# A change to a kernel

A Trainium2 kernel in Tile for eight cores. Each change is traced through the code before it is run; then its result is given, and at the end why.

## The inputs

From the reference program:

~~~python
kernel_name = 'mk_seq_preln_d1_jaxref_r8_396c38'
~~~

The reference program's inputs, by name, type and shape, before any split over the cores:

~~~text
L0_attn_hidden_states: bfloat16 [8, 256, 128]
L0_attn_gate_w: bfloat16 [128, 8]
L0_attn_ln_w: bfloat16 [8, 128]
L0_attn_w_up: bfloat16 [8, 128, 512]
L0_attn_conv_w: bfloat16 [8, 256, 4]
L0_attn_conv_b: bfloat16 [8, 256]
L0_attn_q_w: bfloat16 [8, 64, 4, 4]
L0_attn_k_w: bfloat16 [8, 64, 4, 4]
L0_attn_v_w: bfloat16 [8, 64, 4, 4]
L0_attn_ig_w: bfloat16 [8, 768, 4]
L0_attn_ig_b: bfloat16 [8, 4]
L0_attn_fg_w: bfloat16 [8, 768, 4]
L0_attn_fg_b: bfloat16 [8, 4]
L0_attn_on_w: bfloat16 [8, 256]
L0_attn_skip_w: bfloat16 [8, 256]
L0_attn_w_down: bfloat16 [8, 256, 128]
L0_ffn_router_w: bfloat16 [8, 128]
L0_ffn_w_gate: bfloat16 [8, 128, 256]
L0_ffn_w_up: bfloat16 [8, 128, 256]
L0_ffn_w_down: bfloat16 [8, 256, 128]
~~~

## The kernel

This version passes the check below.

~~~python
import numpy as np
import ml_dtypes
from concourse import mybir
DT = mybir.dt
BF = DT.bfloat16
F16 = DT.float16
F32 = DT.float32
AF = mybir.ActivationFunctionType
OP = mybir.AluOpType
AX = mybir.AxisListType
ET = mybir.EngineType
C, CF = 96, 112
LNEXP, SILU = "natural_log_exp_and_others", "silu_and_others"
PIECES = 4
def input_shard_spec():
    cores = ("core_a", "core_b", "hbm")
    own = {"q_w": 4, "k_w": 4, "v_w": 4, "ig_w": 3, "skip_w": 2, "on_w": 2, "w_down": 3}
    spec = {f"L0_attn_{k}": (cores,) + (None,) * (n - 1) for k, n in own.items()}
    spec["L0_attn_hidden_states"] = (cores, None, None)
    return spec
def _consts():
    p = np.arange(128)
    ident = np.eye(128)
    tri = (p[:, None] <= p[None, :]).astype(float)
    iota2 = np.broadcast_to(np.repeat(np.arange(1, 129), 2)[None, :], (128, 256)).astype(float)
    mask4 = (p[:, None] // 4 == p[None, :] // 4).astype(float)
    cent = np.eye(128) - (p[:, None] // 64 == p[None, :] // 64) / 64.0
    allc = np.concatenate([ident, tri, iota2, mask4, cent], 1)
    n = np.arange(32)
    rep = (n[:, None] == p[None, :] // 4).astype(float)
    reps = np.concatenate([rep] + [rep * (p[None, :] % 4 == b) for b in range(4)], 1)
    sel = np.zeros((32, 8, 256))
    for e in range(8):
        for h in range(4):
            sel[4 * e + h, e, h * 64:(h + 1) * 64] = 1
    bf = ml_dtypes.bfloat16
    return allc.astype(bf), reps.astype(bf), sel.reshape(32, 2048).astype(bf)
def kernel(tc, ins, outs):
    nc = tc.nc
    pe, act, dve, gp = nc.tensor, nc.scalar, nc.vector, nc.gpsimd
    g = {k[3:]: v for k, v in ins.items()}
    x_in = g["attn_hidden_states"]
    out = outs[0]
    allc, reps, sel = _consts()
    c_dram = nc.inline_tensor(allc, name="c_all")
    r_dram = nc.inline_tensor(reps, name="c_rep")
    s_dram = nc.inline_tensor(sel, name="c_sel")
    def bc(ap, shape):
        return ap.to_broadcast(shape)
    with tc.sbuf_pool(name="w", bufs=1) as wp, \
            tc.psum_pool(name="ps", bufs=1) as pp, tc.psum_pool(name="pacc", bufs=1) as pa, \
            nc.allow_non_contiguous_dma(reason="layouts"), \
            nc.allow_low_precision(reason="16-bit operands"), \
            tc.manual_schedule():
        def W(name, shape, dt=BF):
            return wp.tile(shape, dt, name=name, tag=name)
        turn = [0]
        def PS(dt=F32, n=512, b=None):
            if b is None:
                b = turn[0] % 6
                turn[0] += 1
            return pp.tile([128, n], dt, name=f"ps{b}", tag=f"ps{b}")
        def load(name, shape, src, eng=None, dst=None):
            t = W(name, shape)
            (eng or nc.sync).dma_start(out=t[:] if dst is None else dst(t), in_=src)
            return t
        act.preload_act_table_set(SILU)
        x = load("x", [128, 2, 128], x_in[0].rearrange("(p t) d -> p t d", t=2))
        cst = load("cst", [128, 256], c_dram[:, 0:256])
        gate = load("gate", [128, 8], g["attn_gate_w"][:, :])
        rp = load("rp", [32, 640], r_dram[:, :])
        nat = W("nat", [32, 6, 16])
        for i, nm in ((2, "v"), (1, "k"), (0, "q")):
            nc.sync.dma_start(out=nat[:, 2 * i:2 * i + 2], in_=g[f"attn_{nm}_w"].rearrange("e (f n) o b -> n (e f) (o b)", f=2))
        wup = W("wup", [128, 8, 512])
        wup_src = g["attn_w_up"].rearrange("e d c -> d e c")
        def load_up(i):
            nc.sync.dma_start(out=wup[:, 2 * i:2 * i + 2, :], in_=wup_src[:, 2 * i:2 * i + 2, :])
        cst2 = load("cst2", [128, 512], c_dram[:, 256:768])
        nig = load("nig", [32, 6, 16], g["attn_ig_w"].rearrange("e (c n o) h -> n (e c) (o h)", c=6, o=4))
        load_up(0)
        load_up(1)
        load_up(2)
        load_up(3)
        sko = W("sko", [128, 2, 2])
        nc.sync.dma_start(out=sko[:, 0, :], in_=g["attn_skip_w"].rearrange("e (f p) -> p (e f)", f=2))
        nc.sync.dma_start(out=sko[:, 1, :], in_=g["attn_on_w"].rearrange("e (f p) -> p (e f)", f=2))
        wdn = load("wdn", [128, 2, 128], g["attn_w_down"].rearrange("e (f p) d -> p (e f) d", f=2))
        cw_n = W("cw_n", [16, 512])
        ln_n = W("ln_n", [8, 128])
        cb_n = W("cb_n", [16, 128])
        gp.dma_start(out=ln_n[:], in_=g["attn_ln_w"][:, :])
        gp.dma_start(out=cw_n[:], in_=g["attn_conv_w"].rearrange("e (f p) k -> (e f) (p k)", f=2))
        gp.dma_start(out=cb_n[:], in_=g["attn_conv_b"].rearrange("e (f p) -> (e f) p", f=2))
        igb_n = load("igb_n", [32, 1], g["attn_ig_b"].rearrange("e (h o) -> (e h) o", o=1))
        rw_n = load("rw_n", [8, 128], g["ffn_router_w"][:, :])
        ident, tri = cst[:, 0:128], cst[:, 128:256]
        iota2, mask4, cent = cst2[:, 0:256], cst2[:, 256:384], cst2[:, 384:512]
        ones = W("ones", [128, 512])
        dve.memset(ones[:], 1.0)
        lns = W("lns", [32, 1], F32)
        dve.memset(lns[:], float(-28.0 * np.log(2.0)))
        mh = W("mh", [128, 1], F32)
        dve.memset(mh[:], -0.5)
        zl = W("zl", [128, 128])
        gp.memset(zl[:], 0.0)
        fbank = [pa.tile([128, 512], F32, name="fill", tag="fill")]
        def fill(n, cols=512):
            fillb = fbank[0]
            for _ in range(n):
                pe.matmul(fillb[:, 0:cols], lhsT=ones[:, 0:128], rhs=ones[:, 0:cols], start=True, stop=True)
        fill(5)
        def ln_stats(src, tag):
            st = W("st" + tag, [128, 2, 6], F32)
            mv = W("mv" + tag, [128, 2, 2], F32)
            for t in range(2):
                dve.bn_stats(st[:, t, :], src[:, t, :])
            for t in range(2):
                dve.bn_aggr(mv[:, t, :], st[:, t, :])
            return mv
        def route(lps, tag):
            l3 = lps[:, 0:16].rearrange("p (t e) -> p t e", t=2)
            mx = W("mx" + tag, [128, 2, 8], F32)
            mk = W("mk" + tag, [128, 2, 8])
            for t in range(2):
                dve.max(mx[:, t, :], lps[:, 8 * t:8 * t + 8])
            dve.tensor_tensor(mk[:], l3, bc(mx[:, :, 1:2], [128, 2, 8]), OP.is_ge)
            cps = PS()
            pe.matmul(cps[:, 0:8], lhsT=tri, rhs=mk[:, 0, :], start=True, stop=True)
            pe.matmul(cps[:, 8:16], lhsT=tri, rhs=mk[:, 1, :], start=True, stop=False)
            pe.matmul(cps[:, 8:16], lhsT=ones[:, 0:128], rhs=mk[:, 0, :], start=False, stop=True)
            return l3, mx, mk, W("pm" + tag, [128, 2, 8]), cps
        def slot_of(pm, cps, mk):
            dve.tensor_tensor(pm[:].rearrange("p t e -> p (t e)"), cps[:, 0:16], mk[:].rearrange("p t e -> p (t e)"), OP.mult)
        def count_over(mk, cap, tag, b=None):
            cps = PS(b=b)
            pe.matmul(cps[:, 0:8], lhsT=ones[:, 0:128], rhs=mk[:, 0, :], start=True, stop=False)
            pe.matmul(cps[:, 0:8], lhsT=ones[:, 0:128], rhs=mk[:, 1, :], start=False, stop=True)
            m = W("cm" + tag, [128, 8], F32)
            dve.max(m[:], cps[:, 0:8])
            o = W("co" + tag, [1, 1], F32)
            dve.tensor_scalar(o[:], m[0:1, 0:1], -float(cap), None, OP.add)
            return o
        def onehot(P, pm, q, cap):
            dve.tensor_tensor(P[:, q],
                              bc(iota2[:, 0:2 * cap].rearrange("p (c e) -> p c e", e=2).unsqueeze(1), [128, 2, cap, 2]),
                              bc(pm[:, :, 2 * q:2 * q + 2].unsqueeze(2), [128, 2, cap, 2]), OP.is_equal)
        def gather(P, xn_, q, cap, b=None):
            gps = PS(b=b)
            for t in range(2):
                pe.matmul(gps[:, 0:2 * cap], lhsT=xn_[:, t, :], rhs=P[:, q, t].rearrange("p c e -> p (c e)"),
                          start=(t == 0), stop=(t == 1))
            return gps[:, 0:2 * cap].rearrange("p (c e) -> p e c", e=2)
        def weigh_p(Pw, P, w_, cap, q, eng):
            for t in range(2):
                eng.tensor_tensor(Pw[:, q, t], P[:, q, t], bc(w_[:, t, 2 * q:2 * q + 2].unsqueeze(1), [128, cap, 2]), OP.mult)
        def make_pt(Pw, PT, cap, q, on_act=True, b=None):
            tp = PS(BF, 1024, b)
            for e in range(2):
                for t in range(2):
                    i = 2 * e + t
                    pe.transpose(tp[0:cap, 128 * i:128 * i + 128], Pw[:, q, t, :, e], ident)
            (act.copy if on_act else dve.tensor_copy)(PT[0:cap, 2 * q:2 * q + 2].rearrange("p e t k -> p (e t k)"), tp[0:cap, 0:512])
        def scatter_begin():
            ops = pa.tile([128, 512], F32, name="acc", tag="acc")
            pe.matmul(ops[:, 0:256], lhsT=zl[:], rhs=ones[:, 0:256], start=True, stop=True)
            return ops
        def scatter(ops, PT, y, cap, q):
            for t in range(2):
                for e in (2 * q, 2 * q + 1):
                    pe.matmul(ops[:, 128 * t:128 * t + 128], lhsT=PT[0:cap, e, t, :], rhs=y[0:cap, e, :],
                              start=False, stop=True, skip_group_check=True)
        natv = nat[:].rearrange("n s (o b) -> n s o b", o=4)
        par = W("par", [128, 40], F32)
        lnw, cw, cb = par[:, 0:8], par[:, 8:24], par[:, 24:40]
        T = W("T", [128, 6, 4])
        Rv = W("Rv", [128, 2, 4])
        m4 = bc(mask4.rearrange("p (n b) -> p n b", b=4).unsqueeze(1), [128, 2, 32, 4])
        BDV = W("BDV", [128, 2, 128])
        my_m = W("my_m", [128, 256], F16)
        my_v = W("my_v", [128, 272])
        my_l = W("my_l", [128, 512])
        own_ps = pa.tile([128, 512], F32, name="acc", tag="acc")
        par_ps = PS(BF, 1024, 4)
        Tq, Rv_, Kx = own_ps[:, 0:24], own_ps[:, 32:40], own_ps[:, 64:96]
        def own_pe1():
            pe.transpose(par_ps[:, 0:8], ln_n[:], ident[0:8, 0:8])
            pe.transpose(par_ps[:, 8:24], cw_n[:].rearrange("q (p k) -> q p k", k=4)[:, :, 3], ident[0:16, 0:16])
            pe.transpose(par_ps[:, 24:40], cb_n[:], ident[0:16, 0:16])
            for o in range(4):
                pe.matmul(Rv_, lhsT=rp[:, 128 + 128 * o:256 + 128 * o], rhs=natv[:, 4:6, o, :], start=(o == 0), stop=(o == 3))
            pe.matmul(Kx, lhsT=rp[:, 0:128], rhs=nat[:, 2:4].rearrange("n s x -> n (s x)"), start=True, stop=True)
            for b in range(4):
                pe.matmul(Tq, lhsT=rp[:, 128 + 128 * b:256 + 128 * b], rhs=natv[:, :, :, b], start=(b == 0), stop=(b == 3))
        def own_dve1():
            dve.tensor_copy(T[:].rearrange("p s o -> p (s o)"), Tq)
            dve.tensor_copy(Rv[:].rearrange("p s b -> p (s b)"), Rv_)
            dve.tensor_tensor(prod[:], bc(T[:, 0:2, :].unsqueeze(2), [128, 2, 4, 4]), Kx.rearrange("p (s o b) -> p s b o", s=2, o=4), OP.mult)
        prod = W("prod", [128, 2, 4, 4], F32)
        Mb = W("Mb", [128, 2, 4], F16)
        def own_dve2():
            dve.tensor_reduce(Mb[:], prod[:], AX.X, OP.add)
            dve.tensor_tensor(my_m[:].rearrange("p (s n b) -> p s n b", s=2, b=4), bc(Mb[:].unsqueeze(2), [128, 2, 32, 4]), m4, OP.mult)
        def own_dve3():
            dve.tensor_tensor(BDV[:].rearrange("p s (n b) -> p s n b", b=4), bc(Rv[:].unsqueeze(2), [128, 2, 32, 4]), m4, OP.mult)
        def own_pe2():
            for f in range(2):
                pe.matmul(own_ps[:, 256 + 128 * f:384 + 128 * f], lhsT=BDV[:, f, :], rhs=cent, start=True, stop=True)
            pe.matmul(own_ps[:, 128:224], lhsT=rp[:, 0:128], rhs=nig[:].rearrange("n c x -> n (c x)"), start=True, stop=True)
        pg = W("pg", [128, 6, 4, 4], F32)
        gr = W("gr", [128, 6, 4], F32)
        def own_dve4():
            dve.tensor_tensor(pg[:], bc(T[:].unsqueeze(2), [128, 6, 4, 4]), own_ps[:, 128:224].rearrange("p (c o h) -> p c h o", c=6, o=4), OP.mult)
        def own_dve5():
            dve.tensor_reduce(gr[:], pg[:], AX.X, OP.add)
        def own_dve7():
            gp.tensor_tensor(my_v[:, 256:264].rearrange("p (f h) -> p f h", f=2), gr[:, 0:2], gr[:, 2:4], OP.add)
            gp.tensor_copy(my_v[:, 264:272].rearrange("p (f h) -> p f h", f=2), gr[:, 4:6])
        def own_dve6():
            for i in range(2):
                gp.tensor_tensor(my_l[:, 256 * i:256 * i + 256].rearrange("p (f d) -> p f d", f=2), wdn[:],
                                 bc(sko[:, i, :].unsqueeze(2), [128, 2, 128]), OP.mult)
        M = W("M", [128, 8, 256], F16)
        VC = W("VC", [128, 8, 272])
        L = W("L", [128, 8, 512])
        selon = W("selon", [32, 8, 2, 128])
        fg = W("fg", [128, 8, 256])
        fu = W("fu", [128, 8, 256])
        fd = W("fd", [128, 8, 2, 128])
        def load_late():
            for t in (selon[0:1, 0, 0, 0:1], fg[0:1, 0, 0:1], fu[0:1, 0, 0:1], fd[0:1, 0, 0, 0:1]):
                gp.memset(t, 0.0)
            nc.sync.dma_start(out=selon[:].rearrange("r e f c -> r (e f c)"), in_=s_dram[:, :])
            nc.sync.dma_start(out=fg[:], in_=g["ffn_w_gate"].rearrange("e d c -> d e c"))
            nc.sync.dma_start(out=fu[:], in_=g["ffn_w_up"].rearrange("e d c -> d e c"))
            nc.sync.dma_start(out=fd[:].rearrange("p e f d -> p e (f d)"), in_=g["ffn_w_down"].rearrange("e (p f) d -> p e (f d)", f=2))
        def spread_ig():
            for f in range(2):
                def dg(t):
                    return t[:].rearrange("p (e k) -> p e k", k=68)[:, :, 32 * f:32 * f + 4]
                gp.tensor_copy(dg(GA), VC[:, :, 256 + 4 * f:260 + 4 * f])
                gp.tensor_copy(dg(GX), VC[:, :, 264 + 4 * f:268 + 4 * f])
        pl = W("pl", [128, 8], F32)
        we = W("we", [128, 2, 8])
        th = W("th", [128, 2, 8], F32)
        we_steps = [
            lambda: act.activation(th[:], dl[:], AF.Tanh),
            lambda: dve.tensor_scalar(th[:], th[:], 0.5, 0.5, OP.mult, OP.add),
            lambda: dve.tensor_tensor(we[:], th[:], mk[:], OP.mult)]
        igb = W("igb", [32, 1], F32)
        rwc = W("rwc", [128, 8], F32)
        identf = W("identf", [128, 128], F32)
        def prep_f1():
            lpb = PS(BF, 1024, 5)
            pe.transpose(lpb[:, 0:8], rw_n[:], ident[0:8, 0:8])
            dve.tensor_copy(pl[:], lpb[:, 0:8])
        def prep_f2():
            rs_ps = PS(b=5)
            pe.matmul(rs_ps[:, 0:8], lhsT=onesf[:], rhs=pl[:], start=True, stop=True)
            dve.scalar_tensor_tensor(rwc[:], rs_ps[:, 0:8], -1.0 / 128.0, pl[:], OP.mult, OP.add)
        mv = ln_stats(x, "a")
        vv = W("vv", [128, 2, 2], F32)
        dve.tensor_scalar(vv[:, 0, :], mv[:, :, 1], 1e-5, None, OP.add)
        dve.tensor_scalar(vv[:, 1, :], mv[:, :, 1], 1.0 + 1e-5, 1e-10, OP.mult, OP.add)
        rr = W("rr", [128, 2, 2], F32)
        gp.tensor_tensor(rr[:], vv[:], bc(mh[:, 0:1].unsqueeze(2), [128, 2, 2]), OP.pow)
        hm = W("hm", [128, 8, 2, 32])
        gp.memset(hm[:], 0.0)
        hmf = hm[:].rearrange("p e f j -> p (e f j)")
        for i in range(16):
            gp.memset(hmf[0:64, 34 * i:34 * i + 1], 8.0)
            gp.memset(hmf[64:128, 34 * i + 1:34 * i + 2], 8.0)
        GA = W("GA", [128, 544])
        GX = W("GX", [128, 544])
        gp.memset(GA[:], 0.0)
        gp.memset(GX[:], 0.0)
        onesf = W("onesf", [128, 128], F32)
        gp.memset(onesf[:], 1.0)
        xt_ps = PS(BF, 1024)
        for t in range(2):
            pe.transpose(xt_ps[:, 128 * t:128 * t + 128], x[:, t, :], ident)
        gs_ps = PS()
        pe.matmul(gs_ps[:, 0:8], lhsT=ones[:, 0:128], rhs=gate[:], start=True, stop=True)
        fill(7, 128)
        xT = W("xT", [128, 256])
        act.copy(xT[:], xt_ps[:, 0:256])
        gc = W("gc", [128, 8], F32)
        ghl = W("ghl", [128, 2, 8])
        dve.scalar_tensor_tensor(gc[:], gs_ps[:, 0:8], -1.0 / 128.0, gate[:], OP.mult, OP.add)
        dve.scalar_tensor_tensor(ghl[:, 0, :], gs_ps[:, 0:8], -1.0 / 128.0, gate[:], OP.mult, OP.add)
        dve.tensor_tensor(ghl[:, 1, :], gc[:], ghl[:, 0, :], OP.subtract)
        nmr = W("nmr", [128, 2], F32)
        dve.scalar_tensor_tensor(nmr[:], mv[:, :, 0], -1.0, rr[:, 1, :], OP.mult, OP.mult)
        lps = PS()
        for t in range(2):
            for i in range(2):
                pe.matmul(lps[:, 8 * t:8 * t + 8], lhsT=xT[:, 128 * t:128 * t + 128], rhs=ghl[:, i, :], start=(i == 0), stop=(i == 1))
        own_pe1()
        fill(2, 128)
        xn = W("xn", [128, 2, 128], F16)
        for t in range(2):
            act.activation(xn[:, t, :], x[:, t, :], AF.Identity, bias=nmr[:, t:t + 1], scale=rr[:, 1, t:t + 1])
        act.copy(par[:], par_ps[:, 0:40])
        l3, mx, mk, pm, cps = route(lps, "a")
        fill(4, 128)
        dl = W("dl", [128, 2, 8], F32)
        hs = W("hs", [128, 2, 1], F32)
        dve.tensor_tensor(hs[:], mx[:, :, 0:1], mx[:, :, 1:2], OP.add)
        own_dve1()
        slot_of(pm, cps, mk)
        dve.scalar_tensor_tensor(dl[:], bc(hs[:], [128, 2, 8]), -0.5, l3, OP.mult, OP.add)
        P = W("Pa", [128, 4, 2, C, 2])
        Pw = W("Pwa", [128, 4, 2, C, 2])
        onehot(P, pm, 0, C)
        dve.tensor_tensor(dl[:], dl[:], bc(rr[:, 0, :].unsqueeze(2), [128, 2, 8]), OP.mult)
        def v4(ps, cap=C):
            return ps[:, 0:4 * cap].rearrange("p (s c) -> p s c", s=4)
        def attn(pm, first, hooks):
            xg = W("xga", [128, 8, C], F16)
            PT = W("PTa", [128, 8, 2, 128])
            accs = []
            sz, Bt, At, vz, sq = (W(n, [128, 16, C]) for n in ("sz", "Bt", "At", "vz", "sq"))
            xm, ca, pr = (W(n, [128, 16, C], F16) for n in ("xm", "ca", "pr"))
            mps, zps, h = {}, {}, hooks
            gvs = {}
            def gatm(q):
                gvs[q] = gather(P, xn, q, C, (5, 0, 5, 0)[q])
            def gat(q):
                dve.tensor_tensor(xg[:, 2 * q:2 * q + 2, :], gvs[q], bc(lnw[:, 2 * q:2 * q + 2].unsqueeze(2), [128, 2, C]), OP.mult)
            def up(q):
                for d, o, b in ((mps, 0, (1, 3, 5, 1)[q]), (zps, 256, (2, 4, 0, 2)[q])):
                    d[q] = PS(b=b)
                    for i in range(4):
                        e, f = 2 * q + i // 2, i % 2
                        pe.matmul(d[q][:, C * i:C * i + C], lhsT=wup[:, e, o + 128 * f:o + 128 * f + 128], rhs=xg[:, e, :], start=True, stop=True)
            def acts(q):
                S = slice(4 * q, 4 * q + 4)
                for i in range(4):
                    s = 4 * q + i
                    act.activation(ca[:, s, :], mps[q][:, C * i:C * i + C], AF.Silu, bias=cb[:, s:s + 1], scale=cw[:, s:s + 1])
                act.activation(sz[:, S, :], v4(zps[q]), AF.Silu)
            def xmc(q):
                dve.tensor_copy(xm[:, 4 * q:4 * q + 4, :], v4(mps[q]))
            def qk(q):
                S = slice(4 * q, 4 * q + 4)
                tp = PS(b=(3, 4, 5, 5)[q])
                for i in range(4):
                    s = 4 * q + i
                    pe.matmul(tp[:, C * i:C * i + C], lhsT=M[:, s // 2, 128 * (s % 2):128 * (s % 2) + 128], rhs=ca[:, s, :], start=True, stop=True)
                dve.scalar_tensor_tensor(pr[:, S, :], v4(tp), 1.0 / 64.0, ca[:, S, :], OP.mult, OP.mult)
            vps = {}
            def vals(q):
                vals_mm(q)
                vals_ev(q)
            def vals_mm(q):
                vps[q] = vp = PS(b=(3, 4, 0, 1)[q])
                for i in range(4):
                    s = 4 * q + i
                    pe.matmul(vp[:, C * i:C * i + C], lhsT=VC[:, s // 2, 128 * (s % 2):128 * (s % 2) + 128], rhs=xm[:, s, :], start=True, stop=True)
            def vals_ev(q):
                S = slice(4 * q, 4 * q + 4)
                vp = vps[q]
                if q == 0:
                    vs = W("vs", [128, 4, C])
                    dve.tensor_scalar(vs[:], v4(vp), 1.0 / 16.0, None, OP.mult)
                    dve.tensor_tensor(vz[:, S, :], vs[:], sz[:, S, :], OP.mult)
                    dve.tensor_tensor(sq[:, S, :], vs[:], vs[:], OP.mult)
                else:
                    dve.scalar_tensor_tensor(vz[:, S, :], v4(vp), 1.0 / 16.0, sz[:, S, :], OP.mult, OP.mult)
                    act.activation(sq[:, S, :], v4(vp), AF.Square, scale=1.0 / 16.0)
            def mkb(q):
                S = slice(4 * q, 4 * q + 4)
                gp.tensor_tensor(Bt[:, S, :], ca[:, S, :], sz[:, S, :], OP.mult)
            def two_pts():
                tp = pa.tile([128, 1024], BF, name="acc", tag="acc")
                for i in range(8):
                    pe.transpose(tp[0:C, 128 * i:128 * i + 128], Pw[:, i // 4, i % 2, :, i // 2 % 2], ident)
                for q in range(2):
                    dve.tensor_copy(PT[0:C, 2 * q:2 * q + 2].rearrange("p e t k -> p (e t k)"), tp[0:C, 512 * q:512 * q + 512])
            def red(q, src, col, dst):
                for i in range(4):
                    s = 4 * q + i
                    pe.matmul(dst[:, col:col + C], lhsT=hm[:, s // 2, s % 2, :], rhs=src[:, s, :], start=False, stop=True, skip_group_check=True)
            def sig(q, acc):
                for i in range(4):
                    s = 4 * q + i
                    G = slice(32 * s, 32 * s + 32)
                    pe.matmul(acc[:, C:2 * C], lhsT=GA[:, G], rhs=ca[:, s, :], start=False, stop=True, skip_group_check=True)
                    pe.matmul(acc[:, C:2 * C], lhsT=GX[:, G], rhs=xm[:, s, :], start=False, stop=True, skip_group_check=True)
            if not first:
                onehot(P, pm, 0, C)
            h("own1")
            onehot(P, pm, 1, C)
            h("we")
            gatm(0)
            gatm(1)
            gat(0)
            up(0)
            onehot(P, pm, 2, C)
            gat(1)
            gatm(2)
            up(1)
            onehot(P, pm, 3, C)
            gat(2)
            gatm(3)
            h("own2")
            acts(0)
            fill(2)
            xmc(1)
            gat(3)
            h("own3")
            acts(1)
            up(2)
            fill(1)
            xmc(0)
            h("own4")
            xmc(2)
            acts(2)
            up(3)
            xmc(3)
            acts(3)
            if first:
                two_pts()
            else:
                for q in range(4):
                    weigh_p(Pw, P, we, C, q, dve)
                for q in range(2):
                    make_pt(Pw, PT, C, q, False, b=3)
            h("m")
            acc = pa.tile([128, 512], F32, name="acc", tag="acc")[0:32, :]
            pe.matmul(acc[:, 0:2 * C], lhsT=zl[:, 0:32], rhs=ones[:, 0:2 * C], start=True, stop=True)
            act.preload_act_table_set(LNEXP)
            mkb(0)
            qk(0)
            qk(1)
            h("vc")
            qk(2)
            mkb(1)
            mkb(2)
            mkb(3)
            h("pw")
            red(0, pr, 0, acc)
            vals_mm(0)
            vals_ev(0)
            vals_mm(1)
            vals_ev(1)
            vals_mm(2)
            vals_ev(2)
            qk(3)
            red(1, pr, 0, acc)
            sig(0, acc)
            sig(1, acc)
            vals_mm(3)
            vals_ev(3)
            sig(2, acc)
            sig(3, acc)
            en, t1, nn, q2, sv0 = (W(n, [32, C], F32) for n in ("en", "t1", "nn", "q2", "sv0"))
            dve.tensor_scalar(en[:], acc[:, C:2 * C], igb[:, 0:1], -43.0, OP.add, OP.max)
            act.activation(en[:], en[:], AF.Exp, scale=-1.0)
            red(2, pr, 0, acc)
            red(3, pr, 0, acc)
            accv = PS(b=2)[0:32, :]
            pe.matmul(accv[:, 0:C], lhsT=zl[:, 0:32], rhs=ones[:, 0:C], start=True, stop=True)
            qa, var = acc[:, 0:C], accv[:, 0:C]
            red(0, sq, 0, accv)
            red(1, sq, 0, accv)
            act.activation(q2[:], qa, AF.Square)
            dve.tensor_scalar(en[:], en[:], 1e-6, None, OP.add)
            dve.scalar_tensor_tensor(t1[:], qa, 1e-6, en[:], OP.subtract, OP.max, reverse0=True)
            dve.scalar_tensor_tensor(t1[:], qa, 1e-6, t1[:], OP.add, OP.max)
            dve.scalar_tensor_tensor(nn[:], t1[:], 2e-5, t1[:], OP.mult, OP.mult)
            h("late")
            yb = [PS(b=3), PS(b=4)]
            for t in yb:
                pe.matmul(t[:], lhsT=zl[:], rhs=ones[:], start=True, stop=True)
            def yo(e):
                return yb[e // 2 % 2][0:C, 256 * (e // 4) + 128 * (e % 2):256 * (e // 4) + 128 * (e % 2) + 128]
            def skip(es):
                for e in es:
                    for f in range(2):
                        pe.matmul(yo(e), lhsT=Bt[:, 2 * e + f, :], rhs=L[:, e, 128 * f:128 * f + 128], start=False, stop=True, skip_group_check=True)
            red(2, sq, 0, accv)
            red(3, sq, 0, accv)
            dve.tensor_tensor(q2[:], q2[:], var, OP.mult)
            dve.tensor_tensor(nn[:], nn[:], q2[:], OP.add)
            act.activation(nn[:], nn[:], AF.Ln, scale=2.0 ** -65)
            act.activation(sv0[:], nn[:], AF.Exp, scale=-0.5, bias=lns[:, 0:1])
            h("prep")
            skip(range(8))
            sv = W("sv", [32, C])
            dve.tensor_tensor(sv[:], sv0[:], qa, OP.mult)
            h("res")
            y = W("ya", [128, 8, 128])
            sbs = {}
            def bcast(q):
                sbs[q] = PS(b=(5, 0, 1, 2)[q])
                for i in range(4):
                    s = 4 * q + i
                    pe.matmul(sbs[q][:, C * i:C * i + C], lhsT=selon[:, s // 2, s % 2, :], rhs=sv[:], start=True, stop=True)
            def down(q):
                S = slice(4 * q, 4 * q + 4)
                dve.tensor_tensor(At[:, S, :], v4(sbs[q]), vz[:, S, :], OP.mult)
                for e in (2 * q, 2 * q + 1):
                    for f in range(2):
                        pe.matmul(yo(e), lhsT=At[:, 2 * e + f, :], rhs=L[:, e, 256 + 128 * f:384 + 128 * f], start=False, stop=True, skip_group_check=True)
            def weigh(q, on_act):
                b = yb[q % 2][0:C, 256 * (q // 2):256 * (q // 2) + 256]
                (act.copy if on_act else dve.tensor_copy)(y[0:C, 2 * q:2 * q + 2, :].rearrange("p e d -> p (e d)"), b)
            make_pt(Pw, PT, C, 2, b=1)
            bcast(0)
            bcast(1)
            down(0)
            bcast(2)
            down(1)
            weigh(0, True)
            bcast(3)
            act.preload_act_table_set(SILU)
            make_pt(Pw, PT, C, 3, b=5)
            weigh(1, True)
            down(2)
            ops = scatter_begin()
            weigh(2, True)
            down(3)
            scatter(ops, PT, y, C, 0)
            scatter(ops, PT, y, C, 1)
            scatter(ops, PT, y, C, 2)
            weigh(3, False)
            scatter(ops, PT, y, C, 3)
            return ops[:, 0:256].rearrange("p (t d) -> p t d", t=2)
        res = W("res", [128, 2, 128], F32)
        ovc = []
        def hooks(i):
            if i == "own2":
                weigh_p(Pw, P, we, C, 0, gp)
                own_dve2()
                cc.remote_dma_broadcast_einops(M[:], my_m[:], remote_sem=cc.sems[0], repeat="R p f -> S p R f")
                weigh_p(Pw, P, we, C, 1, gp)
                own_dve3()
                own_pe2()
            if i == "own3":
                own_dve4()
                own_dve5()
                dve.tensor_copy(my_v[:, 0:256], own_ps[:, 256:512])
                own_dve7()
                cc.remote_dma_broadcast_einops(VC[:], my_v[:], remote_sem=cc.sems[1], repeat="R p f -> S p R f")
            if i == "own4":
                own_dve6()
                cc.remote_dma_broadcast_einops(L[:], my_l[:], remote_sem=cc.sems[2], repeat="R p f -> S p R f")
                load_late()
            if i == "we":
                for st in we_steps:
                    st()
            if i == "m":
                cc.wait_inc(cc.sems[0], 16, acquire=[M[:]])
            if i == "vc":
                cc.wait_inc(cc.sems[1], 16, acquire=[VC[:]])
                spread_ig()
            if i == "pw":
                weigh_p(Pw, P, we, C, 2, gp)
                weigh_p(Pw, P, we, C, 3, gp)
                dve.tensor_copy(igb[:], igb_n[:])
            if i == "late":
                cc.wait_inc(cc.sems[2], 16, acquire=[L[:]])
            if i == "prep":
                prep_f1()
                gp.tensor_copy(identf[:], ident)
                prep_f2()
                ovc.append(count_over(mk, C, "a", 0))
            if i == "res":
                a1 = W("a1", [128, 2, 2], F32)
                gp.tensor_scalar(a1[:, 0, :], rr[:, 0, :], 1.0, None, OP.add)
                gp.tensor_tensor(a1[:, 1, :], rr[:, 0, :], mv[:, :, 0], OP.mult)
                for t in range(2):
                    gp.tensor_scalar(res[:, t, :], x[:, t, :], a1[:, 0, t:t + 1], a1[:, 1, t:t + 1], OP.mult, OP.subtract)
        with tc.collective(replica_groups=[list(range(8))], shared_outs=[M[:], VC[:], L[:]], sems=3) as cc:
            oa = attn(pm, True, hooks)
        x2 = W("x2", [128, 2, 128], F32)
        for t in range(2):
            dve.tensor_tensor(x2[:, t, :], oa[:, t, :], res[:, t, :], OP.add)
        def ffn_front():
            fill(2, 256)
            x2T = W("x2T", [128, 256], F32)
            lps2 = PS()
            for t in range(2):
                x2t_ps = PS()
                pe.transpose(x2t_ps[:, 0:128], x2[:, t, :], identf[:])
                act.copy(x2T[:, 128 * t:128 * t + 128], x2t_ps[:, 0:128])
            fill(2)
            for t in range(2):
                pe.matmul(lps2[:, 8 * t:8 * t + 8], lhsT=x2T[:, 128 * t:128 * t + 128], rhs=rwc[:], start=True, stop=True)
            fill(3)
            mv2 = ln_stats(x2, "f")
            r2 = W("r2", [128, 2], F32)
            dve.tensor_scalar(r2[:], mv2[:, :, 1], 1e-5, None, OP.add)
            gp.tensor_tensor(r2[:], r2[:], bc(mh[:, 0:1], [128, 2]), OP.pow)
            nmr2 = W("nmr2", [128, 2], F32)
            dve.scalar_tensor_tensor(nmr2[:], mv2[:, :, 0], -1.0, r2[:], OP.mult, OP.mult)
            xn2 = W("xn2", [128, 2, 128])
            for t in range(2):
                act.activation(xn2[:, t, :], x2[:, t, :], AF.Identity, bias=nmr2[:, t:t + 1], scale=r2[:, t:t + 1])
            l3f, _, mk2, pm2, cps2 = route(lps2, "f")
            ex2 = W("ex2", [128, 2, 8], F32)
            dve.tensor_tensor(ex2[:], l3f, bc(r2[:].unsqueeze(2), [128, 2, 8]), OP.mult)
            act.activation(ex2[:], ex2[:], AF.Tanh, scale=0.5)
            fill(3)
            slot_of(pm2, cps2, mk2)
            P2 = W("Pf", [128, 4, 2, CF, 2])
            onehot(P2, pm2, 0, CF)
            ge = W("ge", [128, 2, 8])
            sg = W("sg", [128, 2, 8], F32)
            sm2 = W("sm2", [128, 2], F32)
            gates = [
                lambda: dve.tensor_scalar(sg[:], ex2[:], 0.5, 0.5, OP.mult, OP.add),
                lambda: dve.tensor_tensor(sg[:], sg[:], mk2[:], OP.mult),
                lambda: dve.tensor_reduce(sm2[:], sg[:], AX.X, OP.add),
                lambda: dve.tensor_scalar(sm2[:], sm2[:], 1e-10, None, OP.add),
                lambda: dve.reciprocal(sm2[:], sm2[:]),
                lambda: dve.tensor_tensor(ge[:], sg[:], bc(sm2[:].unsqueeze(2), [128, 2, 8]), OP.mult)]
            return P2, pm2, mk2, xn2, ge, gates
        def ffn(P2, pm2, xn2, ge, gates, first, mid=lambda i: None):
            xg2 = W("xgf", [128, 8, CF])
            PT2 = W("PTf", [128, 8, 2, 128])
            sl = W("sl", [128, 16, CF])
            hh = W("hh", [128, 16, CF])
            y2 = W("yf", [128, 8, 128])
            gpsd, upsd = {}, {}
            Pw2 = W("Pwf", [128, 4, 2, CF, 2])
            gvs = {}
            def gatm(q):
                gvs[q] = gather(P2, xn2, q, CF)
            def gat(q, on_act=True):
                (act.copy if on_act else dve.tensor_copy)(xg2[:, 2 * q:2 * q + 2, :], gvs[q])
            def up(q):
                for d, w in ((gpsd, fg), (upsd, fu)):
                    d[q] = PS()
                    for i in range(4):
                        e, f = 2 * q + i // 2, i % 2
                        pe.matmul(d[q][:, CF * i:CF * i + CF], lhsT=w[:, e, :].rearrange("p (c f) -> p f c", f=2)[:, f, :], rhs=xg2[:, e, :], start=True, stop=True)
            def silu(q):
                act.activation(sl[:, 4 * q:4 * q + 4, :], v4(gpsd[q], CF), AF.Silu)
            def mul(q):
                S = slice(4 * q, 4 * q + 4)
                dve.tensor_tensor(hh[:, S, :], v4(upsd[q], CF), sl[:, S, :], OP.mult)
            def down(q, on_act=True):
                yp = PS()
                for e2 in range(2):
                    e = 2 * q + e2
                    for f in range(2):
                        pe.matmul(yp[0:CF, 128 * e2:128 * e2 + 128], lhsT=hh[:, 2 * e + f, :], rhs=fd[:, e, f, :], start=(f == 0), stop=(f == 1))
                (act.copy if on_act else dve.tensor_copy)(y2[0:CF, 2 * q:2 * q + 2, :].rearrange("p e d -> p (e d)"), yp[0:CF, 0:256])
            G = list(gates) + [lambda: None] * 8
            if not first:
                onehot(P2, pm2, 0, CF)
            gatm(0)
            onehot(P2, pm2, 1, CF)
            G[0]()
            gat(0, False)
            G[1]()
            gatm(1)
            fill(1, 256)
            up(0)
            onehot(P2, pm2, 2, CF)
            G[2]()
            gat(1)
            silu(0)
            gatm(2)
            up(1)
            gat(2)
            onehot(P2, pm2, 3, CF)
            G[3]()
            gatm(3)
            silu(1)
            mid(0)
            G[4]()
            mul(0)
            G[5]()
            gat(3)
            up(2)
            mul(1)
            G[6]()
            weigh_p(Pw2, P2, ge, CF, 0, gp)
            weigh_p(Pw2, P2, ge, CF, 1, gp)
            down(0)
            silu(2)
            weigh_p(Pw2, P2, ge, CF, 2, dve)
            up(3)
            mul(2)
            down(1)
            silu(3)
            weigh_p(Pw2, P2, ge, CF, 3, dve)
            make_pt(Pw2, PT2, CF, 2)
            mul(3)
            make_pt(Pw2, PT2, CF, 0)
            down(2)
            ops = scatter_begin()
            make_pt(Pw2, PT2, CF, 3)
            down(3, False)
            make_pt(Pw2, PT2, CF, 1, False)
            scatter(ops, PT2, y2, CF, 0)
            scatter(ops, PT2, y2, CF, 2)
            mid(1)
            scatter(ops, PT2, y2, CF, 3)
            scatter(ops, PT2, y2, CF, 1)
            return ops[:, 0:256].rearrange("p (t d) -> p t d", t=2)
        P2, pm2, mk2, xn2, ge, gates = ffn_front()
        ovr = []
        def check_counts(i):
            if i == 0:
                over = W("over", [1, 1], DT.int32)
                dve.tensor_tensor(over[:], ovc[0][:], count_over(mk2, CF, "f")[:], OP.max)
                ovr.append(over)
            else:
                ovr.append(nc.values_load(ovr[0][0:1, 0:1]))
        of = ffn(P2, pm2, xn2, ge, gates, True, check_counts)
        mine = W("mine", [128, 2, 128])
        dve.tensor_tensor(mine[:], of, x2[:], OP.add)
        with tc.If(ovr[1] > 0):
            for off in range(C, 256, C):
                pmo = W("pmo", [128, 2, 8])
                dve.tensor_scalar(pmo[:], pm[:], -float(off), None, OP.add)
                oa = attn(pmo, False, lambda i: None)
                dve.tensor_tensor(x2[:], oa, x2[:], OP.add)
            P2, pm2, mk2, xn2, ge, gates = ffn_front()
            x3 = W("x3", [128, 2, 128], F32)
            dve.tensor_copy(x3[:], x2[:])
            for off in range(0, 256, CF):
                pmo2 = W("pmo2", [128, 2, 8])
                dve.tensor_scalar(pmo2[:], pm2[:], -float(off), None, OP.add)
                of = ffn(P2, pmo2, xn2, ge, gates if off == 0 else [], False)
                dve.tensor_tensor(x3[:], of, x3[:], OP.add)
            dve.tensor_copy(mine[:], x3[:])
        H = 128 // PIECES
        every = [W(f"every{i}", [H, 8, 256]) for i in range(PIECES)]
        minep = mine[:].rearrange("p t d -> p (t d)")
        with tc.collective(replica_groups=[list(range(8))], shared_outs=[t[:] for t in every], sems=PIECES) as cc:
            for i in range(PIECES):
                cc.remote_dma_broadcast_einops(every[i][:], minep[H * i:H * i + H], remote_sem=cc.sems[i], repeat="R p f -> S p R f")
            for i in range(PIECES):
                cc.wait_inc(cc.sems[i], 16, acquire=[every[i][:]])
        ov_ = out[:, :, :].rearrange("r (p t) d -> p r (t d)", p=128)
        for i in range(PIECES):
            nc.sync.dma_start(out=ov_[H * i:H * i + H], in_=every[i][:])
~~~

## The check

Each version is built for the chip and then run in the instruction-level simulator with its race detector on. The run must end, and the outputs must be finite and agree with the reference within bounds. A version can fail by a data race, a semaphore race, a deadlock, NaN or inf, wrong values, a read of memory that it has not written, or a refusal by the build. The simulator fills memory that was never written with NaN and refuses most reads of bytes that still belong to an earlier tile. Tile gives a tile its slot at its first write; tiles of one tag take their slots in the order in which the code first writes them, while other ready work may be reordered; a deadlock over slots is found when the kernel is built.

## Change 1, to the kernel above

~~~diff
--- before.py
+++ after.py
@@ -98,8 +98,11 @@
         iota2, mask4, cent = cst2[:, 0:256], cst2[:, 256:384], cst2[:, 384:512]
         ones = W("ones", [128, 512])
         dve.memset(ones[:], 1.0)
-        lns = W("lns", [32, 1], F32)
-        dve.memset(lns[:], float(-28.0 * np.log(2.0)))
+        lns = W("lns", [128, 3], F32)
+        SQE = float(np.sqrt(2e-5))
+        dve.memset(lns[:, 0:1], float(-28.0 * np.log(2.0)))
+        dve.memset(lns[:, 1:2], 1e-6 * SQE)
+        dve.memset(lns[:, 2:3], 1e-5)
         mh = W("mh", [128, 1], F32)
         dve.memset(mh[:], -0.5)
         zl = W("zl", [128, 128])
@@ -132,12 +135,12 @@
             return l3, mx, mk, W("pm" + tag, [128, 2, 8]), cps
         def slot_of(pm, cps, mk):
             dve.tensor_tensor(pm[:].rearrange("p t e -> p (t e)"), cps[:, 0:16], mk[:].rearrange("p t e -> p (t e)"), OP.mult)
-        def count_over(mk, cap, tag, b=None):
-            cps = PS(b=b)
-            pe.matmul(cps[:, 0:8], lhsT=ones[:, 0:128], rhs=mk[:, 0, :], start=True, stop=False)
-            pe.matmul(cps[:, 0:8], lhsT=ones[:, 0:128], rhs=mk[:, 1, :], start=False, stop=True)
+        def count_over(mk, cap, tag, cps=None):
+            cps = PS()[:, 0:8] if cps is None else cps
+            pe.matmul(cps, lhsT=ones[:, 0:128], rhs=mk[:, 0, :], start=True, stop=False)
+            pe.matmul(cps, lhsT=ones[:, 0:128], rhs=mk[:, 1, :], start=False, stop=True)
             m = W("cm" + tag, [128, 8], F32)
-            dve.max(m[:], cps[:, 0:8])
+            dve.max(m[:], cps)
             o = W("co" + tag, [1, 1], F32)
             dve.tensor_scalar(o[:], m[0:1, 0:1], -float(cap), None, OP.add)
             return o
@@ -250,14 +253,15 @@
         igb = W("igb", [32, 1], F32)
         rwc = W("rwc", [128, 8], F32)
         identf = W("identf", [128, 128], F32)
-        def prep_f1():
-            lpb = PS(BF, 1024, 5)
-            pe.transpose(lpb[:, 0:8], rw_n[:], ident[0:8, 0:8])
-            dve.tensor_copy(pl[:], lpb[:, 0:8])
-        def prep_f2():
-            rs_ps = PS(b=5)
-            pe.matmul(rs_ps[:, 0:8], lhsT=onesf[:], rhs=pl[:], start=True, stop=True)
-            dve.scalar_tensor_tensor(rwc[:], rs_ps[:, 0:8], -1.0 / 128.0, pl[:], OP.mult, OP.add)
+        def prep1(b):
+            t = PS(b=b)
+            pe.matmul(t[:, 0:8], lhsT=rw_n[:], rhs=ident[0:8, 0:8], start=True, stop=True)
+            ovc.append(count_over(mk, C, "a", t[:, 16:24]))
+            dve.tensor_copy(pl[:], t[:, 0:8])
+            return t
+        def prep2(t):
+            pe.matmul(t[:, 32:40], lhsT=onesf[:], rhs=pl[:], start=True, stop=True)
+            dve.scalar_tensor_tensor(rwc[:], t[:, 32:40], -1.0 / 128.0, pl[:], OP.mult, OP.add)
         mv = ln_stats(x, "a")
         vv = W("vv", [128, 2, 2], F32)
         dve.tensor_scalar(vv[:, 0, :], mv[:, :, 1], 1e-5, None, OP.add)
@@ -360,23 +364,17 @@
             def vals_ev(q):
                 S = slice(4 * q, 4 * q + 4)
                 vp = vps[q]
-                if q == 0:
-                    vs = W("vs", [128, 4, C])
-                    dve.tensor_scalar(vs[:], v4(vp), 1.0 / 16.0, None, OP.mult)
-                    dve.tensor_tensor(vz[:, S, :], vs[:], sz[:, S, :], OP.mult)
-                    dve.tensor_tensor(sq[:, S, :], vs[:], vs[:], OP.mult)
-                else:
-                    dve.scalar_tensor_tensor(vz[:, S, :], v4(vp), 1.0 / 16.0, sz[:, S, :], OP.mult, OP.mult)
-                    act.activation(sq[:, S, :], v4(vp), AF.Square, scale=1.0 / 16.0)
+                dve.scalar_tensor_tensor(vz[:, S, :], v4(vp), 1.0 / 16.0, sz[:, S, :], OP.mult, OP.mult)
+                act.activation(sq[:, S, :], v4(vp), AF.Square, scale=1.0 / 16.0)
             def mkb(q):
                 S = slice(4 * q, 4 * q + 4)
                 gp.tensor_tensor(Bt[:, S, :], ca[:, S, :], sz[:, S, :], OP.mult)
-            def two_pts():
-                tp = pa.tile([128, 1024], BF, name="acc", tag="acc")
+            def two_pts(q0, b):
+                tp = PS(BF, 1024, b)
                 for i in range(8):
-                    pe.transpose(tp[0:C, 128 * i:128 * i + 128], Pw[:, i // 4, i % 2, :, i // 2 % 2], ident)
-                for q in range(2):
-                    dve.tensor_copy(PT[0:C, 2 * q:2 * q + 2].rearrange("p e t k -> p (e t k)"), tp[0:C, 512 * q:512 * q + 512])
+                    pe.transpose(tp[0:C, 128 * i:128 * i + 128], Pw[:, q0 + i // 4, i % 2, :, i // 2 % 2], ident)
+                return [lambda q=q: act.copy(PT[0:C, 2 * (q0 + q):2 * (q0 + q) + 2].rearrange("p e t k -> p (e t k)"), tp[0:C, 512 * q:512 * q + 512])
+                        for q in range(2)]
             def red(q, src, col, dst):
                 for i in range(4):
                     s = 4 * q + i
@@ -419,13 +417,9 @@
             up(3)
             xmc(3)
             acts(3)
-            if first:
-                two_pts()
-            else:
+            if not first:
                 for q in range(4):
                     weigh_p(Pw, P, we, C, q, dve)
-                for q in range(2):
-                    make_pt(Pw, PT, C, q, False, b=3)
             h("m")
             acc = pa.tile([128, 512], F32, name="acc", tag="acc")[0:32, :]
             pe.matmul(acc[:, 0:2 * C], lhsT=zl[:, 0:32], rhs=ones[:, 0:2 * C], start=True, stop=True)
@@ -454,21 +448,28 @@
             vals_ev(3)
             sig(2, acc)
             sig(3, acc)
-            en, t1, nn, q2, sv0 = (W(n, [32, C], F32) for n in ("en", "t1", "nn", "q2", "sv0"))
+            en, aq, nn, q2, sv0 = (W(n, [32, C], F32) for n in ("en", "aq", "nn", "q2", "sv0"))
+            accv = PS(b=2)[0:32, :]
+            qa, var = acc[:, 0:C], accv[:, 0:C]
             dve.tensor_scalar(en[:], acc[:, C:2 * C], igb[:, 0:1], -43.0, OP.add, OP.max)
-            act.activation(en[:], en[:], AF.Exp, scale=-1.0)
             red(2, pr, 0, acc)
             red(3, pr, 0, acc)
-            accv = PS(b=2)[0:32, :]
+            act.activation(en[:], en[:], AF.Exp, scale=-1.0)
+            act.activation(aq[:], qa, AF.Abs)
+            act.activation(q2[:], qa, AF.Square)
+            dve.tensor_tensor(nn[:], aq[:], en[:], OP.max)
+            act.activation(nn[:], nn[:], AF.Square, scale=SQE, bias=lns[0:32, 1:2])
+            h("prep1")
             pe.matmul(accv[:, 0:C], lhsT=zl[:, 0:32], rhs=ones[:, 0:C], start=True, stop=True)
-            qa, var = acc[:, 0:C], accv[:, 0:C]
             red(0, sq, 0, accv)
             red(1, sq, 0, accv)
-            act.activation(q2[:], qa, AF.Square)
-            dve.tensor_scalar(en[:], en[:], 1e-6, None, OP.add)
-            dve.scalar_tensor_tensor(t1[:], qa, 1e-6, en[:], OP.subtract, OP.max, reverse0=True)
-            dve.scalar_tensor_tensor(t1[:], qa, 1e-6, t1[:], OP.add, OP.max)
-            dve.scalar_tensor_tensor(nn[:], t1[:], 2e-5, t1[:], OP.mult, OP.mult)
+            red(2, sq, 0, accv)
+            red(3, sq, 0, accv)
+            dve.tensor_tensor(q2[:], q2[:], var, OP.mult)
+            dve.tensor_tensor(nn[:], nn[:], q2[:], OP.add)
+            act.activation(nn[:], nn[:], AF.Ln, scale=2.0 ** -65)
+            act.activation(sv0[:], nn[:], AF.Exp, scale=-0.5, bias=lns[0:32, 0:1])
+            h("prep2")
             h("late")
             yb = [PS(b=3), PS(b=4)]
             for t in yb:
@@ -479,24 +480,25 @@
                 for e in es:
                     for f in range(2):
                         pe.matmul(yo(e), lhsT=Bt[:, 2 * e + f, :], rhs=L[:, e, 128 * f:128 * f + 128], start=False, stop=True, skip_group_check=True)
-            red(2, sq, 0, accv)
-            red(3, sq, 0, accv)
-            dve.tensor_tensor(q2[:], q2[:], var, OP.mult)
-            dve.tensor_tensor(nn[:], nn[:], q2[:], OP.add)
-            act.activation(nn[:], nn[:], AF.Ln, scale=2.0 ** -65)
-            act.activation(sv0[:], nn[:], AF.Exp, scale=-0.5, bias=lns[:, 0:1])
-            h("prep")
-            skip(range(8))
-            sv = W("sv", [32, C])
-            dve.tensor_tensor(sv[:], sv0[:], qa, OP.mult)
-            h("res")
-            y = W("ya", [128, 8, 128])
             sbs = {}
             def bcast(q):
                 sbs[q] = PS(b=(5, 0, 1, 2)[q])
                 for i in range(4):
                     s = 4 * q + i
                     pe.matmul(sbs[q][:, C * i:C * i + C], lhsT=selon[:, s // 2, s % 2, :], rhs=sv[:], start=True, stop=True)
+            def bcast_all():
+                for q in (2, 3, 0, 1):
+                    bcast(q)
+            pts = two_pts(0, 5)
+            skip(range(8))
+            pts += two_pts(2, 0)
+            sv = W("sv", [32, C])
+            dve.tensor_tensor(sv[:], sv0[:], qa, OP.mult)
+            for p in pts:
+                p()
+            bcast_all()
+            h("res")
+            y = W("ya", [128, 8, 128])
             def down(q):
                 S = slice(4 * q, 4 * q + 4)
                 dve.tensor_tensor(At[:, S, :], v4(sbs[q]), vz[:, S, :], OP.mult)
@@ -506,29 +508,22 @@
             def weigh(q, on_act):
                 b = yb[q % 2][0:C, 256 * (q // 2):256 * (q // 2) + 256]
                 (act.copy if on_act else dve.tensor_copy)(y[0:C, 2 * q:2 * q + 2, :].rearrange("p e d -> p (e d)"), b)
-            make_pt(Pw, PT, C, 2, b=1)
-            bcast(0)
-            bcast(1)
+            down(2)
+            down(3)
+            weigh(2, True)
             down(0)
-            bcast(2)
+            weigh(3, True)
             down(1)
+            ops = scatter_begin()
+            scatter(ops, PT, y, C, 2)
             weigh(0, True)
-            bcast(3)
-            act.preload_act_table_set(SILU)
-            make_pt(Pw, PT, C, 3, b=5)
-            weigh(1, True)
-            down(2)
-            ops = scatter_begin()
-            weigh(2, True)
-            down(3)
+            scatter(ops, PT, y, C, 3)
             scatter(ops, PT, y, C, 0)
+            weigh(1, False)
             scatter(ops, PT, y, C, 1)
-            scatter(ops, PT, y, C, 2)
-            weigh(3, False)
-            scatter(ops, PT, y, C, 3)
             return ops[:, 0:256].rearrange("p (t d) -> p t d", t=2)
         res = W("res", [128, 2, 128], F32)
-        ovc = []
+        ovc, prep_t = [], []
         def hooks(i):
             if i == "own2":
                 weigh_p(Pw, P, we, C, 0, gp)
@@ -561,11 +556,11 @@
                 dve.tensor_copy(igb[:], igb_n[:])
             if i == "late":
                 cc.wait_inc(cc.sems[2], 16, acquire=[L[:]])
-            if i == "prep":
-                prep_f1()
+            if i == "prep1":
+                prep_t.append(prep1(5))
+            if i == "prep2":
                 gp.tensor_copy(identf[:], ident)
-                prep_f2()
-                ovc.append(count_over(mk, C, "a", 0))
+                prep2(prep_t[0])
             if i == "res":
                 a1 = W("a1", [128, 2, 2], F32)
                 gp.tensor_scalar(a1[:, 0, :], rr[:, 0, :], 1.0, None, OP.add)
@@ -591,8 +586,8 @@
             fill(3)
             mv2 = ln_stats(x2, "f")
             r2 = W("r2", [128, 2], F32)
-            dve.tensor_scalar(r2[:], mv2[:, :, 1], 1e-5, None, OP.add)
-            gp.tensor_tensor(r2[:], r2[:], bc(mh[:, 0:1], [128, 2]), OP.pow)
+            act.activation(r2[:], mv2[:, :, 1], AF.Ln, bias=lns[:, 2:3])
+            act.activation(r2[:], r2[:], AF.Exp, scale=-0.5)
             nmr2 = W("nmr2", [128, 2], F32)
             dve.scalar_tensor_tensor(nmr2[:], mv2[:, :, 0], -1.0, r2[:], OP.mult, OP.mult)
             xn2 = W("xn2", [128, 2, 128])
@@ -600,8 +595,10 @@
                 act.activation(xn2[:, t, :], x2[:, t, :], AF.Identity, bias=nmr2[:, t:t + 1], scale=r2[:, t:t + 1])
             l3f, _, mk2, pm2, cps2 = route(lps2, "f")
             ex2 = W("ex2", [128, 2, 8], F32)
-            dve.tensor_tensor(ex2[:], l3f, bc(r2[:].unsqueeze(2), [128, 2, 8]), OP.mult)
-            act.activation(ex2[:], ex2[:], AF.Tanh, scale=0.5)
+            for t in range(2):
+                dve.tensor_scalar(ex2[:, t, :], l3f[:, t, :], r2[:, t:t + 1], -80.0, OP.mult, OP.max)
+            act.activation(ex2[:], ex2[:], AF.Exp, scale=-1.0)
+            act.preload_act_table_set(SILU)
             fill(3)
             slot_of(pm2, cps2, mk2)
             P2 = W("Pf", [128, 4, 2, CF, 2])
@@ -610,7 +607,8 @@
             sg = W("sg", [128, 2, 8], F32)
             sm2 = W("sm2", [128, 2], F32)
             gates = [
-                lambda: dve.tensor_scalar(sg[:], ex2[:], 0.5, 0.5, OP.mult, OP.add),
+                lambda: dve.tensor_scalar(sg[:], ex2[:], 1.0, None, OP.add),
+                lambda: dve.reciprocal(sg[:], sg[:]),
                 lambda: dve.tensor_tensor(sg[:], sg[:], mk2[:], OP.mult),
                 lambda: dve.tensor_reduce(sm2[:], sg[:], AX.X, OP.add),
                 lambda: dve.tensor_scalar(sm2[:], sm2[:], 1e-10, None, OP.add),
~~~

### Trace

1. The hunks, in order.
 - `lns` grows from [32,1] to [128,3]: a log constant, `1e-6*SQE`, and 1e-5.
 - `count_over` takes a PSUM slice instead of a bank number.
 - `prep_f1/prep_f2` become `prep1(b)`/`prep2(t)`, both in one F32 tile of tag ps5: columns 0:8, 16:24, 32:40.
 - `vals_ev` drops tile `vs` and its q==0 branch.
 - `two_pts(q0, b)` moves from tag acc to ps`b` and returns its two copies as lambdas.
 - The early PT work is removed.
 - The normalizer uses `aq` in place of `t1`, and all four `red(.., sq, ..)` come earlier.
 - `bcast_all`, the `down`/`weigh`/`scatter` order and the SILU preload move.
 - `ffn_front` uses Ln/Exp for `r2` and Exp for the sigmoid; `gates` grows from 6 to 7.

2. `lns`. Three memsets fill all three columns on 128 partitions. Readers are `lns[0:32, 1:2]`, `lns[0:32, 0:1]` and `lns[:, 2:3]`, each written at the start under that name. All are [P,1] F32 bias operands matching their outputs' partitions (32, 32, 128).

3. `prep1(5)`. Does the count group damage the transposed router weight in the same bank? `pe.matmul(t[:, 0:8], lhsT=rw_n[:], rhs=ident[0:8, 0:8], start=True, stop=True)` has K=8 and gives [128,8] F32, an exact transpose. The count's start=True clears written-bits over the 2 KiB bank but not data, as the Trainium skill's PSUM page states. Columns 0:8 are never accumulated again, so the copy to `pl` reads intact data. The count's second matmul directly follows its first and adds at 16:24, with bits set. `prep2` later writes 32:40 alone with start=True; 0:8 and 16:24 are already consumed or remain intact. That closes.

4. Does holding `t` from prep1 to prep2 block ps5? Earlier ps5 tiles are `qk(2)` and `qk(3)`, both emitted and read before `h("prep1")`. Between the two hooks PE uses only `accv` (ps2) and DVE/ACT use SBUF and `acc`. The next ps5 tile is `two_pts(0, 5)`, after `h("prep2")`, whose DVE read of 32:40 is the last access of `t`. `mk`, `rw_n`, `ident` and `onesf` are all written long before. No cycle.

5. The ps tags through the tail, in first-write order.
 - ps2: `up(3)` zps, read by `acts(3)`; then `accv`, last read at `q2*var`; then `bcast(3)`.
 - ps1: `vals_mm(3)`, read by DVE and ACT in `vals_ev(3)`; then `bcast(2)`.
 - ps0: `vals_mm(2)`; then `two_pts(2, 0)`; then `bcast(1)`.
 - ps5: `two_pts(0, 5)`; then `bcast(0)`.
 - ps3 and ps4: `vals`, then `yb`.
 Could `bcast(0)` or `bcast(1)` wait for PT copies emitted after them? `for p in pts: p()` stands before `bcast_all()`, so all four ACT copies come earlier, and they wait only on the transposes. No wait loop.

6. Tag acc. The sequence is now `own_ps`, `acc`, `ops`. The last read of `own_ps` is `dve.tensor_copy(my_v[:, 0:256], own_ps[:, 256:512])` in own3, before `acc` is first written. `acc` is last read by `sv = sv0*qa`, before `scatter_begin`. The removed `two_pts` tile took no needed wait with it.

7. PT contents. `two_pts(0,5)` reads `Pw` for q 0,1, weighed by gp in own2; `two_pts(2,0)` reads q 2,3, weighed in "pw". In the later-pass branch all four are weighed by DVE. The tile is BF 1024, 2048 bytes: one bank. Eight transposes of 128 columns fill it; for i=0, 3, 7 the indices are (q0, t0, e0), (q0, t1, e1), (q0+1, t1, e1), matching the destination order p,e,t,k. The copy covers rows 0:C, which is what `scatter` reads.

8. Normalizer values. The old chain gives max(|qa|, en)+1e-6, then 2e-5 times its square. The new one takes `max(aq, en)`, then Square(SQE·m + 1e-6·SQE): the same. `en` is at most e^43, about 4.7e18, and its square times 2e-5 is about 4.4e32, finite. The smallest nn is 2e-17, times 2^-65 about 5e-37, still a normal positive number before Ln. `qa` is complete: `red(0..3, pr, 0, acc)` are all emitted before Abs and Square.

9. `accv` accumulation. The zero matmul sets its bits, then sixteen start=False matmuls add. `sq` for q=0 now comes from ACT `Square` with 1/16 scaling, equal to (v/16)²; `vz` is v/16·sz. Each VectorE instruction there has one PSUM input. `nn` goes DVE, ACT, DVE, ACT; Tile orders each.

10. Engine order around the waits. PE reaches the reds after prep1's matmuls, which need no later DVE work; `sq` activations precede on ACT. `h("late")` sits after sv0 but before `skip`, the first reader of `L`, so the acquire still guards it. All three sends precede their waits on every core.

11. Output loop. Is every `y` slice written before its scatter? `down(2)` writes yb[0] 256:512 and `weigh(2)` reads there; `down(3)`/`weigh(3)` use yb[1]; `down(0)` writes yb[0] 0:256 before `weigh(0)`, `down(1)` before `weigh(1, False)`. Scatters run 2,3,0,1, each after its weigh. All `yo` regions were first written by the zl matmul and `skip`, so start=False adds.

12. `ffn_front`. Ln with bias 1e-5 then Exp(-0.5·) gives (var+1e-5)^-0.5, positive argument. `ex2 = max(z, -80)`, Exp(-) at most e^80, about 5.5e34, finite in F32; reciprocal of 1+ex2 is the sigmoid. `r2[:, t:t+1]` is a [128,1] F32 scalar, legal.

13. Seven gates: does the caller run the seventh? `G[0]` to `G[6]` are all called, with `G[6]()` directly before `weigh_p(Pw2, P2, ge, CF, 0, gp)`. `ge` is therefore written before its first read. In the rare branch, chunk 0 runs the gates and later chunks reuse `ge`.

14. Activation tables. In the rare branch a second `attn` starts Silu after LNEXP without a preload. The Trainium skill says the back end places a load before each activation that needs one; this is a speed matter. Abs is a filler function there.

15. Weighing: no fault was found in values, slots or order. The riskiest access is ps5/ps0 reuse between `two_pts` and `bcast`, closed by `for p in pts: p()` ahead of `bcast_all()`. A remaining small risk is a builder rule on the explicit table preloads. The forecast is a pass.

Verdict before the run: it passes the check (chance of passing: 87 in 100).

### Result

The version passed the check.

## Why change 1 passed

A near version deadlocked:

~~~text
concourse.bass_interp.DeadlockException: Deadlock detected!
Tile ps1_652 (needed by I-653, InstMatmult from kernel.py::258) is waiting for a slot of tag 'ps1' (without tag= or offset=, a tile's tag is its name) of pool 'ps' (bufs=1); all of that tag's slots are held by ps1_632.
If the tiles on a line above must be live at the same time, raise bufs= for their tag or give some of them another tag.
Core 0, ins I-654, InstTensorCopy from kernel.py::259 deadlocked waiting for instruction I-653, InstMatmult from kernel.py::258 to complete in instruction I-654
[cut]
~~~

From that version to this one (the hunks that bear on the fault; 2 others are left out):

~~~diff
--- before.py
+++ after.py
@@ -254,12 +254,13 @@
         rwc = W("rwc", [128, 8], F32)
         identf = W("identf", [128, 128], F32)
-        def prep_f1():
-            lpb = PS(BF, 1024, 1)
-            pe.transpose(lpb[:, 0:8], rw_n[:], ident[0:8, 0:8])
-            dve.tensor_copy(pl[:], lpb[:, 0:8])
-        def prep_f2():
-            rs_ps = PS(b=1)
-            pe.matmul(rs_ps[:, 0:8], lhsT=onesf[:], rhs=pl[:], start=True, stop=True)
-            dve.scalar_tensor_tensor(rwc[:], rs_ps[:, 0:8], -1.0 / 128.0, pl[:], OP.mult, OP.add)
+        def prep1(b):
+            t = PS(b=b)
+            pe.matmul(t[:, 0:8], lhsT=rw_n[:], rhs=ident[0:8, 0:8], start=True, stop=True)
+            ovc.append(count_over(mk, C, "a", t[:, 16:24]))
+            dve.tensor_copy(pl[:], t[:, 0:8])
+            return t
+        def prep2(t):
+            pe.matmul(t[:, 32:40], lhsT=onesf[:], rhs=pl[:], start=True, stop=True)
+            dve.scalar_tensor_tensor(rwc[:], t[:, 32:40], -1.0 / 128.0, pl[:], OP.mult, OP.add)
         mv = ln_stats(x, "a")
         vv = W("vv", [128, 2, 2], F32)
@@ -459,4 +460,5 @@
             dve.tensor_tensor(nn[:], aq[:], en[:], OP.max)
             act.activation(nn[:], nn[:], AF.Square, scale=SQE, bias=lns[0:32, 1:2])
+            h("prep1")
             pe.matmul(accv[:, 0:C], lhsT=zl[:, 0:32], rhs=ones[:, 0:C], start=True, stop=True)
             red(0, sq, 0, accv)
@@ -468,4 +470,5 @@
             act.activation(nn[:], nn[:], AF.Ln, scale=2.0 ** -65)
             act.activation(sv0[:], nn[:], AF.Exp, scale=-0.5, bias=lns[0:32, 0:1])
+            h("prep2")
             h("late")
             yb = [PS(b=3), PS(b=4)]
@@ -495,5 +498,4 @@
                 p()
             bcast_all()
-            h("prep")
             h("res")
             y = W("ya", [128, 8, 128])
@@ -555,9 +557,9 @@
             if i == "late":
                 cc.wait_inc(cc.sems[2], 16, acquire=[L[:]])
-            if i == "prep":
-                prep_f1()
+            if i == "prep1":
+                prep_t.append(prep1(5))
+            if i == "prep2":
                 gp.tensor_copy(identf[:], ident)
-                ovc.append(count_over(mk, C, "a", 1))
-                prep_f2()
+                prep2(prep_t[0])
             if i == "res":
                 a1 = W("a1", [128, 2, 2], F32)
~~~

The tightest place is the slot chain of the small router work. In the near version `h("prep")` stood after `bcast_all()` and took bank 1 through `PS(BF, 1024, 1)`, `PS(b=1)` and `count_over(mk, C, "a", 1)`. Tag ps1 has one slot, and `bcast(2)`, written just before, holds it until `down(2)` reads `sbs[2]`. The message says tile ps1_652 waits for a slot held by ps1_632 and that InstMatmult I-653 needs it. ps1_632 is the `bcast(2)` tile: the message does not name its source, but that is the last `ps1` tile written before the hook, and tiles of one tag take the slot in written order. `down(2)` is written after the hook, and its VectorE read sits behind the hook's VectorE work, which waits for the blocked matmul.

The rule follows from the message and the written order, which `tc.manual_schedule()` makes each engine's order: under it, with bufs=1, a tile whose holder is released only by work queued behind it never gets its slot.

Here `prep_t.append(prep1(5))` and `h("prep2")` run before `two_pts(0, 5)` and all four `bcast` tiles. The single ps5 tile follows `qk(3)`, whose VectorE read is already written, and `prep2` is its last use. The column ranges 0:8, 16:24 and 32:40 share the bank safely: a later `start=True` clears bits, not data, by the PSUM page.

On a chip. No chip run of this version is shown, and a pass in the simulator leaves that open.

The trace in hindsight. The forecast was right. Step 1 is wrong that all four `red(.., sq, ..)` come earlier: only `red(2, sq, 0, accv)` and `red(3, sq, 0, accv)` move ahead of `h("late")`, while the first two now follow the matmuls of `prep1`. Step 4 decided it for the router work, step 5 for the tail banks. Step 4 says earlier ps5 tiles are "`qk(2)` and `qk(3)`": the gather tiles `(5, 0, 5, 0)[q]` and `up(2)` (5 in `(1, 3, 5, 1)`) also use it, and are read earlier too. Step 4 also says PE uses "only `accv` (ps2)" between the hooks, which holds; its next words, that DVE/ACT use SBUF and `acc`, are false, since nothing reads `acc` there and VectorE reads `accv` in `q2*var`, which does not touch ps5. Step 5 gives the ps2 order from "`up(3)` zps" to `accv`, correct by `(2, 4, 0, 2)`. Step 10 holds: `cc.wait_inc` itself holds no engine, and this core's later reads and writes of `L` wait for the count, so `skip` is guarded. The pass settles step 15's doubt about preloads in the simulator. The overflow branch's execution: not run as far as printed.

To carry over. When small work moves among one-slot PSUM tags, check that the previous tile of its tag has its last read written before it, not behind it on the same engine's queue.
